# A change to a kernel

A Trainium2 kernel in raw Bass. Each change is traced through the code before it is run; then its result is given, and at the end why.

## The inputs

From the reference program:

~~~python
kernel_name = 'mk_decoder_preln_d1_seqx_r8_1b7959'
~~~

The reference program's inputs, by name, type and shape:

~~~text
x: float32 [128, 64, 128]
ctx_1024: float32 [128, 64, 128]
L0_attn_wq: float32 [128, 128]
L0_attn_bq: float32 [128]
L0_attn_wk: float32 [128, 128]
L0_attn_bk: float32 [128]
L0_attn_wv: float32 [128, 128]
L0_attn_bv: float32 [128]
L0_attn_wo: float32 [128, 128]
L0_attn_bo: float32 [128]
L0_xattn_Wq: float32 [128, 128]
L0_xattn_bq: float32 [128]
L0_xattn_Wk: float32 [128, 128]
L0_xattn_bk: float32 [128]
L0_xattn_Wv: float32 [128, 128]
L0_xattn_bv: float32 [128]
L0_xattn_Wo: float32 [128, 128]
L0_xattn_bo: float32 [128]
L0_ffn_norm_scale: float32 [128]
L0_ffn_w_router: float32 [8, 128]
L0_ffn_w_up: float32 [8, 512, 128]
L0_ffn_w_down: float32 [8, 128, 256]
~~~

## The kernel

This version passes the check below. Parts that the changes do not touch are left out, as marked.

~~~python
from contextlib import ExitStack
import math
import concourse.bass as bass
from concourse import mybir
F32, BF16 = mybir.dt.float32, mybir.dt.bfloat16
I32, U32 = mybir.dt.int32, mybir.dt.uint32
ALU = mybir.AluOpType
ACT = mybir.ActivationFunctionType
AX = mybir.AxisListType
P = 128
B, L, E, H = 128, 64, 128, 16
D = E // H
D1 = D + 1
T = B * L
NT = T // P
GT = 4
NG = NT // GT
GW = GT * P
NE, HID, TOPK = 8, 256, 2
LAGS = 5
NPAIR = NE * (NE - 1) // 2
NPW = 32
NXI = NPAIR
XS = NXI // 2
UNROLL = 8
NX = 8
AHEAD = 5
PACK = 4
W_E = 2 * HID + 2 * E
ROW = E + 7
DEST, EXPERT, GATE, SLOPE, MEAN = E, E + 1, E + 3, E + 5, E + 6
NTAB = 4
BATCHES = [(0, 4), (4, 4), (8, 4), (12, 3), (15, 1)]
NB = len(BATCHES)
MAXB = max(ng for _, ng in BATCHES) * GT
SEL_SCORED, SEL_GAP, SEL_PICKED = 6, 9, 15
NSORT = 16
LN_EPS, ATT_EPS, RMS_EPS = 1e-5, 1e-6, 1e-6
DIAG_PARTS = [(0, 8), (8, 14), (14, 16)]
HEADS = [(0, 6), (6, 11), (11, 16)]
def need(eng, sem, count):
    if not (isinstance(count, int) and count <= 0):
        eng.wait_ge(sem, count)
def bcast_rows(ap, rows, width):
    return bass.AP(ap.tensor, 0, [[0, rows], [1, width]])
def build(nc, x, ctx_t, ctx_r, wqkv_p, b_all, wo, wq2, wk2, wv2t, wo2, bq2, bk2, bv2, scale, w_router, w_up, w_down,
          tri, stri, ident, iota, dest, walk, place, out):
    with ExitStack() as ctx:
        def sb(name, shape, dt=F32):
            return ctx.enter_context(nc.sbuf_tensor(name, shape, dt))
        def sem(name):
            return ctx.enter_context(nc.semaphore(name))
        def sems(name, n):
            return [sem(f"{name}{i}") for i in range(n)]
        gram_d = nc.dram_tensor("gram_d", (B * L * 2 * L,), F32).ap()
        prob_d = nc.dram_tensor("prob_d", (B * 2 * L,), F32).ap()
        xs_d = nc.dram_tensor("xs_d", (T, ROW), F32).ap()
# ... lines 58 to 81 left out
        NBIAS = 5 * E
# ... lines 83 to 88 left out
        X = sb("X", [P, NT, E])
# ... lines 90 to 101 left out
        R = sb("R", [P, H, D1, D])
# ... lines 103 to 123 left out
        vr_e, mr_e, nb_e, power2 = sb("vr_e", [P, NT]), sb("mr_e", [P, NT]), sb("nb_e", [P, NT]), sb("power2", [P, 2, GT])
        xs = sb("xs", [P, NT, ROW])
        xrT = sb("xrT", [P, GW])
        rev = sb("rev", [P, NE])
        picked = sb("picked", [P, NT, NPW], BF16)
        top, first = sb("top", [P, TOPK, NT]), sb("first", [P, TOPK, NT])
        gap, gap_e, gap_s = (sb(n, [P, NT]) for n in ("gap", "gap_e", "gap_s"))
        used = [sb(f"used{i}", [P, NPAIR]) for i in range(2)]
        rank = sb("rank", [P, NT])
# ... lines 133 to 151 left out
        class Selection:
            def __init__(self, p):
                def tile(at, width):
                    first_col = (p * (7 * NE + 2 * NPAIR) + at) * MAXB
                    return shared[:, first_col:first_col + width * MAXB].rearrange("p (m w) -> p m w", m=MAXB)
                self.equal, self.cand, self.masked = (tile(i * NE, NE) for i in range(3))
                self.chosen = [tile((3 + i) * NE, NE) for i in range(TOPK)]
                self.either = tile(5 * NE, 2 * NE).rearrange("p m (c e) -> p m c e", c=2)
                self.pos, self.mine = tile(7 * NE, NPAIR), tile(7 * NE + NPAIR, NPAIR)
        selection = [Selection(p) for p in range(2)]
        pair_row = shared[:, 0:NT * NPAIR].rearrange("p (t c) -> p t c", c=NPAIR)
        PAIRS = NSORT // 2
        def halves(ap, *dims):
            names = " ".join("abcd"[:len(dims)])
            return ap.bitcast(BF16).rearrange(f"p ({names}) -> p {names}", **dict(zip("abcd", dims)))
        is_low = [halves(shared[:, i * PAIRS * P:(i + 1) * PAIRS * P], PAIRS, P, 2) for i in range(2)]
        SORT = 2 * PAIRS * P
# ... lines 169 to 171 left out
        row_t = R[:].rearrange("p h e d -> p (h e d)")[:, NSORT * NT:NSORT * NT + P]
        xg = [shared[:, i * ROW:(i + 1) * ROW] for i in range(NX)]
        yg = [shared[:, NX * ROW + i * E:NX * ROW + (i + 1) * E] for i in range(NX)]
        LATE = NX * (ROW + E)
        xgT = [shared[:, LATE + i * 2 * P:LATE + (i + 1) * 2 * P] for i in range(2)]
# ... lines 177 to 183 left out
        bank = [ctx.enter_context(nc.psum_tensor(f"bank{i}", [P, 512], F32)) for i in range(8)]
# ... lines 185 to 206 left out
        e_root, e_nb, e_vr, e_ms = sem("e_root"), sem("e_nb"), sem("e_vr"), sem("e_ms")
        f_xr, f_tr, f_xT, f_sc = (sem(n) for n in ("f_xr", "f_tr", "f_xT", "f_sc"))
        f_sel = sems("f_sel", 2)
        s_exp, s_cnt, s_pos, s_used, s_mine, s_slot, s_go = (
            sem(n) for n in ("s_exp", "s_cnt", "s_pos", "s_used", "s_mine", "s_slot", "s_go"))
        s_gate, s_ready = sem("s_gate"), sem("s_ready")
        xs_out = sem("xs_out")
        cleared, made, w_scaled = sem("cleared"), sem("made"), sem("w_scaled")
        o_low, o_tile, o_part, o_whole, o_mm = (sem(n) for n in ("o_low", "o_tile", "o_part", "o_whole", "o_mm"))
# ... lines 216 to 225 left out
        def settle(eng):
            eng.sem_inc(settled, 1)
        def grp(n, i=None):
            if i is None:
                return n, n % 2, n // 2
            return 2 * i + n, n % 2, i + n // 2
        FIRST, LAST = -2, NG + 1
        def slots(eng, slot):
            for n in range(FIRST, 4):
                slot(n, None)
            with eng.Fori(2, (NG - 2) // 2) as i:
                slot(0, i)
                slot(1, i)
            for n in range(NG - 2, LAST + 1):
                slot(n, None)
        def stage(n, i, shift):
            if i is None and not 0 <= n + shift < NG:
                return None
            return grp(n + shift, i)
        def pairs(eng, count, body):
            body(0)
            with eng.Fori(1, count) as i:
                body(i)
        def cross_slots(slot):
            for n in range(-1, NG + 6):
                slot(n)
        def cross_stage(n, shift):
            return grp(n + shift) if 0 <= n + shift < NG else None
        def batch_stage(n, shift):
            for b, (g, ng) in enumerate(BATCHES):
                if g + ng - 1 == n + shift:
                    return b, GT * g, GT * ng
            return None
        def expert_stage(n, i, shift):
            j, m = n + shift, NXI + n + shift
            if i is None:
                return (j, m - XS, m % NX, m // NX) if -XS <= j < NT else None
            return UNROLL * i + j, UNROLL * i + m - XS, m % NX, UNROLL // NX * i + m // NX
        def new_pair(j):
            return [((2 * (j + XS) + h) % NX, (2 * (j + XS) + h) // NX) for h in range(2)]
        def expert_slots(eng, slot):
            for n in range(-XS - 2, UNROLL):
                slot(n, None)
            with eng.Fori(1, NT // UNROLL - 1) as i:
                for n in range(UNROLL):
                    slot(n, i)
            for n in range(NT - UNROLL, NT + 1):
                slot(n, None)
        dyn = bass.ds
        block = ctx.enter_context(nc.Block())
        @block.sync
        def _(sp):
            def x_load(i):
                for k in range(2):
                    need(sp, x_in[k], i * 16)
                    sp.dma_start(X[:, bass.ds((2 * i + k) * GT, GT), :],
                                 x[:, bass.ds((2 * i + k) * GT, GT), :]).then_inc(x_in[k], 16)
            x_load(0)
            n_w = 0
# ... lines 285 to 292 left out
            assert n_w == N_W
            with sp.Fori(1, NG // 2) as i:
                x_load(i)
            for k in range(2):
                sp.dma_start(ct[k][:], ctx_t[:, k * GW:(k + 1) * GW]).then_inc(ct_in[k], 16)
            def gram_store(g, p, r):
                sp.wait_ge(d_gd, g + 1)
                settle(sp)
                need(sp, gram_out[p], 16 * r)
                sp.dma_start(bass.AP(gram_d.tensor, g * (GT * P * 2 * L), [[2 * L, P], [P * 2 * L, GT], [1, 2 * L]]),
                             gd[p][:].rearrange("p t a b -> p t (a b)")).then_inc(gram_out[p], 16)
            def gram_and_context(i):
                for k in range(2):
                    g, p, r = grp(k, i)
                    gram_store(g, p, r)
                    sp.wait_ge(d_k, g + 1)
                    sp.dma_start(ct[p][:], ctx_t[:, bass.ds((g + 2) * GW, GW)]).then_inc(ct_in[p], 16)
            def diagonals(first, last):
                for k in range(2):
                    sp.wait_ge(gram_out[k], 16 * last // 2)
                a, n = first * 2 * GT, (last - first) * 2 * GT
                sp.dma_start(diag[a:a + n], bass.AP(gram_d.tensor, a * L * 2 * L, [[L * 2 * L, n], [2 * L + 1, L], [1, L]])
                             ).then_inc(diag_in, 16)
            for first, last in DIAG_PARTS[:-1]:
# ... lines 317 to 320 left out
                diagonals(first, last)
            for g in (NG - 2, NG - 1):
                gram_store(*grp(g))
            diagonals(*DIAG_PARTS[-1])
            def ctx_load(g, p, r):
                sp.dma_start(ct[p][:], ctx_r[:, dyn(g * GW, GW)]).then_inc(ct_in[p], 16)
            def circ_load(g, p, r):
                for h in range(2):
                    src = bass.AP(prob_d.tensor, g * (GT * 2 * 2 * L) + (h * 2 * L + 1), [[1, L], [2 * 2 * L, GT], [1, L]])
                    sp.dma_start(circ[p][h * L:(h + 1) * L, :, h * L:(h + 1) * L], src).then_inc(circ_in[p], 16)
            sp.wait_ge(d_k, NG)
            for g in range(2):
                ctx_load(*grp(g))
            sp.wait_ge(mean_ch, MEAN_STEPS)
            sp.dma_start(bass.AP(prob_d.tensor, 0, [[2 * L, P], [1, 2 * L]]), prob2[:].rearrange("p a l -> p (a l)")
                         ).then_inc(prob_out, 16)
            sp.wait_ge(prob_out, 16)
            sp.wait_ge(circ_0, 2)
            for g in range(2):
                circ_load(*grp(g))
            def row_store(b, t, m):
                sp.wait_ge(f_xr, t + m)
                sp.wait_ge(e_ms, 2 * b + 2)
                sp.wait_ge(s_gate, 2 * b + 3)
                sp.dma_start(bass.AP(xs_d.tensor, t * P * ROW, [[ROW, P], [P * ROW, m], [1, ROW]]),
                             xs[:, t:t + m, :]).then_inc(xs_out, 16)
            for g in range(NG - 2):
                sp.wait_ge(e_v, g + 1)
                ctx_load(*grp(g + 2))
                sp.wait_ge(e_y, g + 1)
                circ_load(*grp(g + 2))
                if g < NE // 2:
                    own = slice(2 * g, 2 * g + 2)
                    sp.dma_start(w_up_s[:, own], w_up[:, own]).then_inc(w_in, 16)
                    sp.dma_start(w_down_s[:, own], w_down[:, own]).then_inc(w_in, 16)
                b = batch_stage(g, -6)
                if b:
                    row_store(*b)
            for g in range(NG - 2, NG + 6):
                b = batch_stage(g, -6)
                if b:
                    row_store(*b)
        @block.gpsimd
        def _(pool):
            pool.memset(bias3[:], 0.0).then_inc(padded, 1)
            pool.memset(vo3[:], 0.0).then_inc(padded, 1)
            pool.memset(ones3[:], 1.0).then_inc(setup, 1)
            pool.memset(power[:], -0.5).then_inc(setup, 1)
            for k in range(2):
                pool.memset(v9[k][:], 1.0).then_inc(setup, 1)
            pool.memset(ones_f[:], 1.0).then_inc(setup, 1)
            pool.memset(e_pad[:], 0.0).then_inc(made, 1)
            pool.memset(zero[:], 0.0).then_inc(made, 1)
            pool.memset(power2[:], -0.5).then_inc(made, 1)
            pool.memset(used[0][:], 0.0).then_inc(s_used, 1)
            pool.wait_ge(setup, 5)
            def rstd(g, p, stats, seen, ve, ve_sem, rs, rs_sem, mr, mr_sem, nb, nb_sem, normed):
# ... lines 378 to 403 left out
            def slot(n, i):
                a0, a1, c = stage(n, i, 2), stage(n, i, 1), stage(n, i, -1)
                if a1:
                    outer_product(*a1, 0)
                if a0:
                    rstd(a0[0], a0[1], mv_a, a_mv, ve_a, a_ve, rs_a, a_rs, mr_a, a_mr, nb_a, a_nb, a_xh)
                if a1:
                    outer_product(*a1, 1)
                    outer_product(*a1, 2)
                if c:
                    rstd(c[0], c[1], mv_c, c_mv, ve_c, c_ve, rs_c, c_rs, mr_c, c_mr, nb_c, c_nb, d_xh)
                if a1:
                    outer_product(*a1, 3)
            slots(pool, slot)
            for k in range(2):
                nc.gpsimd.memset(circ[k][:], 0.0).then_inc(circ_0, 1)
            def cross_slot(n):
                e = cross_stage(n, 0)
                if e:
                    g, p, r = e
                    own = slice(GT * g, GT * g + GT)
                    pool.wait_ge(e_mv, GT * g + GT)
                    nc.gpsimd.tensor_scalar(vv_e[:, 0, own], mv_e[:, own, 1], 1.0 + RMS_EPS, LN_EPS * RMS_EPS, ALU.mult, ALU.add
                                            ).then_inc(e_ve, 1)
                    nc.gpsimd.tensor_scalar(vv_e[:, 1, own], mv_e[:, own, 1], 1.0, LN_EPS, ALU.mult, ALU.add
                                            ).then_inc(e_ve, 1)
                    pool.wait_ge(e_ve, 2 * g + 2)
                    nc.gpsimd.tensor_tensor(rs_e[:, :, own], vv_e[:, :, own], power2[:], ALU.pow).then_inc(e_rs, 1)
                    pool.wait_ge(e_rs, g + 1)
                    nc.gpsimd.tensor_tensor(mr_e[:, own], mv_e[:, own, 0], rs_e[:, 0, own], ALU.mult).then_inc(e_mr, 1)
                    pool.wait_ge(e_mr, g + 1)
                    nc.gpsimd.tensor_scalar(nb_e[:, own], mr_e[:, own], -1.0, None, ALU.mult).then_inc(e_nb, 1)
            cross_slots(cross_slot)
            def gather(m):
                q = m % NX
                if m >= NXI + NX:
                    pool.wait_ge(yg_out[(m - NXI) % NX], 16 * ((m - NXI) // NX))
                elif m >= NX:
                    pool.wait_ge(x_tr, (m - NX) // 2 + 1)
                    pool.wait_ge(x_eq, 2 * ((m - NX) // 2) + 2)
                rows = row_u[:, NT + m:NT + m + 1] if m < NXI else row_u[:, m - NXI:m - NXI + 1]
                nc.gpsimd.indirect_dma_start(xg[q], None, xs_d[:, :], bass.IndirectOffsetOnAxis(ap=rows, axis=0)
                                             ).then_inc(xg_in[q], 16)
            def write_rows(j):
                q = j % NX
                pool.wait_ge(x_y, XS + j + 1)
                settle(pool)
                nc.gpsimd.indirect_dma_start(
                    out[:, :], bass.IndirectOffsetOnAxis(ap=xg[(NXI + j) % NX][:, DEST:DEST + 1].bitcast(U32), axis=0),
                    yg[q], None).then_inc(yg_out[q], 16)
            pool.wait_ge(xs_out, 16 * NB)
            pool.wait_ge(r_idx, 1)
            settle(pool)
            for m in range(NXI):
                gather(m)
            for j in range(AHEAD):
                gather(NXI + j)
            for j in range(NT):
                if j + AHEAD < NT:
                    gather(NXI + j + AHEAD)
                write_rows(j)
            for q in range(NX):
                pool.wait_ge(yg_out[q], 16 * NT // NX)
        @block.scalar
        def _(act):
            def a_evac_xT(g, p, r):
                act.wait_ge(a_tr, g + 1)
                need(act, a_proj, GT * g)
                nc.scalar.activation(xT[:], bank[0][:], ACT.Copy).then_inc(a_xT, 1)
            def a_evac_proj(g, p, r, k):
                t = GT * g + k
                act.wait_ge(a_proj, t + 1)
                need(act, a_f, t - 1)
                nc.scalar.activation(ex[k % 2][:], bank[1][:, 0:2 * E], ACT.Relu, scale=-1.0).then_inc(a_pev, 1)
                nc.scalar.activation(rl[k % 2][:], bank[1][:, 0:2 * E], ACT.Relu).then_inc(a_pev, 1)
                need(act, a_outer, t - 1)
                nc.scalar.activation(v9[k % 2][:, :, 0:D], bank[1][:, 2 * E:3 * E].rearrange("p (h d) -> p h d", h=H),
                                     ACT.Copy).then_inc(a_pev, 1)
                act.wait_ge(a_pev, 3 * t + 1)
                nc.scalar.activation(ex[k % 2][:], ex[k % 2][:], ACT.Exp, scale=-1.0).then_inc(a_ex, 1)
            def norm(g, p, rs, nb, nb_sem, dst, dst_sem):
                act.wait_ge(nb_sem, g + 1)
                for k in range(GT):
                    nc.scalar.activation(dst[:, k, :], X[:, bass.ds(GT * g + k, 1), :].rearrange("p a b -> p (a b)"),
                                         ACT.Identity, bias=nb[p][:, k:k + 1], scale=rs[p][:, k:k + 1]).then_inc(dst_sem, 1)
            def slot(n, i):
                a0, a1, c, d = (stage(n, i, s) for s in (2, 1, -1, -2))
                if a1:
                    a_evac_xT(*a1)
                if a1:
                    a_evac_proj(*a1, 0)
                if d:
                    g, p, r = d
                    need(act, d_tr, g)
                    norm(g, p, rs_c, nb_c, c_nb, xh2, d_xh)
                if c:
                    act.wait_ge(c_tr, c[0] + 1)
                    need(act, c_y, c[0])
                    nc.scalar.activation(oT[:], bank[5][:], ACT.Copy).then_inc(c_oT, 1)
                if a1:
                    a_evac_proj(*a1, 1)
                if d:
                    act.wait_ge(d_k, d[0] + 1)
                    need(act, d_gram, d[0])
                    nc.scalar.activation(k2T[:], bank[7][:], ACT.Identity, bias=bk2_s[:, 0:1]).then_inc(d_kT, 1)
                    act.wait_ge(d_tr, d[0] + 1)
                    need(act, d_q, d[0])
                    nc.scalar.activation(x2T[:], bank[5][:], ACT.Copy).then_inc(d_xT, 1)
                if a1:
                    a_evac_proj(*a1, 2)
                if a0:
                    g, p, r = a0
                    need(act, a_tr, g)
                    norm(g, p, rs_a, nb_a, a_nb, xh, a_xh)
                if d:
                    act.wait_ge(d_q, d[0] + 1)
                    nc.scalar.activation(q2T[:], bank[7][:], ACT.Identity, bias=bq2_s[:, 0:1]).then_inc(d_qT, 1)
                if a1:
                    a_evac_proj(*a1, 3)
                if d:
                    g, p, r = d
                    act.wait_ge(d_gram, g + 1)
                    need(act, gram_out[p], 16 * r)
                    nc.scalar.activation(gd[p][:], bank[6][:, 0:GT * L].rearrange("p (t l) -> p t l", t=GT)
                                         .unsqueeze(2).broadcast_to([P, GT, 2, L]), ACT.Copy).then_inc(d_gd, 1)
            slots(act, slot)
            act.wait_ge(mean_ch, MEAN_EXP)
            nc.scalar.activation(prob[:], scores[:], ACT.Exp, bias=neg_max[:, 0:1]).then_inc(prob_e, 1)
            act.wait_ge(fold_mm, 1)
            nc.scalar.activation(wvo_s[:], bank[1][:, 0:E], ACT.Copy).then_inc(fold_w, 1)
            def cross_slot(n):
                v, m, f, s = cross_stage(n, 1), cross_stage(n, -1), cross_stage(n, -2), batch_stage(n, -5)
                if f:
                    g = f[0]
                    act.wait_ge(f_tr, g + 1)
                    need(act, f_sc, g)
                    nc.scalar.activation(xrT[:], bank[3][:], ACT.Copy).then_inc(f_xT, 1)
                if s:
                    b, t, w = s
                    act.wait_ge(f_sel[b % 2], SEL_PICKED * (b // 2) + SEL_GAP)
                    nc.scalar.activation(gap_e[:, t:t + w], gap[:, t:t + w], ACT.Exp).then_inc(s_exp, 1)
                if m:
                    g, p, r = m
                    act.wait_ge(e_nb, g + 1)
                    for t in range(GT * g, GT * g + GT):
                        nc.scalar.activation(xs[:, t, 0:E], X[:, t, :], ACT.Identity, bias=nb_e[:, t:t + 1],
                                             scale=rs_e[:, 0, t:t + 1]).then_inc(f_xr, 1)
                    if g == 0:
                        act.wait_ge(made, 2)
                    act.wait_ge(f_xr, GT * g + GT)
                    nc.scalar.activation(X[:, GT * g:GT * g + GT, :].rearrange("p t e -> p (t e)"),
                                         zero[:, 0:1].broadcast_to([P, GW]), ACT.Copy).then_inc(cleared, 1)
                if v:
                    g, p, r = v
                    act.wait_ge(e_v, g + 1)
                    need(act, e_y, g - 1)
                    nc.scalar.activation(u[p][:].rearrange("p t e -> p (t e)"), bank[0][:], ACT.Copy).then_inc(e_u, 1)
                if n == 6:
                    act.wait_ge(w_in, N_W + 16 * NE)
                    nc.scalar.activation(w_up_s, w_up_s, ACT.Copy, scale=scale_s[:, 0:1]).then_inc(w_scaled, 1)
            cross_slots(cross_slot)
            for b in range(NT // NSORT):
                act.wait_ge(o_tile, b + 1)
                need(act, o_mm, b - 1)
                nc.scalar.activation(is_row[b % 2][:, :, 0], is_tile[b % 2], ACT.Copy, scale=row_of).then_inc(o_part, 1)
            def expert_slot(n, i):
                xt, up, ht = (expert_stage(n, i, k) for k in (2, 1, 0))
                if xt:
                    j, t, q, r = xt
                    p, new = n % 2, i is None and j < 0
                    act.wait_ge(x_tr, t + 1)
                    need(act, x_up, 2 * t - 2)
                    wide = (1 + new) * P
# ... lines 577 to 595 left out
        def _(dve):
# ... lines 597 to 599 left out
                def step(ins):
                    nonlocal n
                    n += 1
                    ins.then_inc(bias_ch, 1)
                    dve.wait_ge(bias_ch, n)
# ... lines 605 to 613 left out
            def stats(g, p, st, st_sem, mv, mv_sem, seen, per_group):
                need(dve, mv_sem, GT * g)
                settle(dve)
                for k in range(GT):
                    nc.vector.bn_stats(st[:, k, :], X[:, bass.ds(GT * g + k, 1), :].rearrange("p a b -> p (a b)")
                                       ).then_inc(st_sem, 1)
                dve.wait_ge(st_sem, GT * g + GT)
                need(dve, seen, per_group * (g - 1))
                settle(dve)
                for k in range(GT):
                    nc.vector.bn_aggr(mv[p][:, k, :], st[:, k, :]).then_inc(mv_sem, 1)
            def stats_e(g):
                need(dve, e_mv, GT * g)
                for k in range(GT):
                    nc.vector.bn_stats(st_e[:, k, :], X[:, GT * g + k, :]).then_inc(e_st, 1)
                dve.wait_ge(e_st, GT * g + GT)
                for k in range(GT):
                    nc.vector.bn_aggr(mv_e[:, GT * g + k, :], st_e[:, k, :]).then_inc(e_mv, 1)
            def times_q(g, p, r, k):
                t = GT * g + k
                need(dve, b_red, t)
                for c, (lo, hi) in enumerate(HEADS):
                    n_h = hi - lo
                    dve.wait_ge(b_run, 3 * t + c + 1)
# ... lines 638 to 645 left out
            def slot(n, i):
                a0, a1, b, c = (stage(n, i, s) for s in (2, 1, 0, -1))
                if b:
                    times_q(*b, 0)
                if c:
                    g, p, r = c
                    dve.wait_ge(b_red, GT * g + GT)
                    need(dve, c_on, g)
                    nc.vector.tensor_scalar(den[:], nd[p][:, :, :, D].rearrange("p t h -> p (t h)"), ATT_EPS, None, ALU.add
                                            ).then_inc(c_den, 1)
                    dve.wait_ge(c_den, 2 * g + 1)
                    nc.vector.reciprocal(rden[:], den[:]).then_inc(c_den, 1)
                    dve.wait_ge(c_den, 2 * g + 2)
                    need(dve, c_tr, g)
                    nc.vector.tensor_tensor(
                        on[:].rearrange("p t (h d) -> p (t h) d", h=H), nd[p][:, :, :, 0:D].rearrange("p t h d -> p (t h) d"),
                        rden[:].unsqueeze(2).broadcast_to([P, GT * H, D]), ALU.mult).then_inc(c_on, 1)
                if b:
                    times_q(*b, 1)
                if a0:
                    g, p, r = a0
                    dve.wait_ge(x_in[p], 16 * r + 16)
                    stats(g, p, st_a, a_st, mv_a, a_mv, a_nb, 1)
                if i is None and n == FIRST:
                    split_biases()
                if b:
                    times_q(*b, 2)
                if c:
                    g, p, r = c
                    dve.wait_ge(c_y, g + 1)
                    dve.wait_ge(a_xh, GT * g + GT)
                    xg = X[:, bass.ds(GT * g, GT), :]
                    nc.vector.tensor_tensor(xg, xg, bank[6][:].rearrange("p (t e) -> p t e", t=GT), ALU.add
                                            ).then_inc(c_x1, 1)
                    dve.wait_ge(c_x1, c[0] + 1)
                    stats(c[0], c[1], st_c, c_st, mv_c, c_mv, c_nb, 1)
                if b:
                    times_q(*b, 3)
            slots(dve, slot)
            dve.wait_ge(w_in, N_W)
            nc.vector.tensor_copy(xs[:, :, DEST:DEST + 1].bitcast(U32), dest_s[:].unsqueeze(2)).then_inc(s_gate, 1)
            nc.vector.tensor_copy(bv2_wide[:], bv2_s[:, 0:1].broadcast_to([P, P])).then_inc(fold_wide, 1)
            nc.vector.tensor_scalar(wr_s[:], wr_s[:], scale_s[:, 0:1], None, ALU.mult).then_inc(setup, 1)
# ... lines 689 to 700 left out
                def step(ins):
                    nonlocal n
                    n += 1
                    ins.then_inc(fold_ch, 1)
                    dve.wait_ge(fold_ch, n)
# ... lines 706 to 716 left out
            def mean_step(ins, wait=True):
                nonlocal n
                n += 1
                ins.then_inc(mean_ch, 1)
                if wait:
                    dve.wait_ge(mean_ch, n)
            dve.wait_ge(diag_in, 16 * len(DIAG_PARTS))
            mean_step(nc.vector.tensor_reduce(mean_all[:], diag.rearrange("p t l -> p l t"), AX.X, ALU.add))
            mean_step(nc.vector.tensor_scalar(mean[:], mean_all[:], 1.0 / E, None, ALU.mult))
# ... lines 726 to 743 left out
            mean_step(nc.vector.reciprocal(prob_r[:], prob_sum[:]))
            falling = bass.AP(prob[:].tensor, L - 1, [[L, P], [0, 2], [-1, L - 1]])
            mean_step(nc.vector.tensor_scalar(prob2[:, :, 1:L], falling, prob_r[:, 0:1], None, ALU.mult), False)
            mean_step(nc.vector.tensor_scalar(prob2[:, :, 0:1], prob[:, 0:1].unsqueeze(1).broadcast_to([P, 2, 1]),
                                              prob_r[:, 0:1], None, ALU.mult), False)
            assert n == MEAN_STEPS
            def tiles(ap, m, w):
                return ap.unsqueeze(1).broadcast_to([P, m, w])
            def each(ap, m, w):
                return ap.unsqueeze(2).broadcast_to([P, m, w])
            def first_choice(b, t, m):
                at, chain, sel = SEL_PICKED * (b // 2), f_sel[b % 2], selection[b % 2]
                own = slice(t, t + m)
                sc = bank[4 + 2 * (b % 2)][:, 0:m * NE].rearrange("p (m e) -> p m e", e=NE)
                dve.wait_ge(f_sc, (t + m) // GT)
                nc.vector.tensor_reduce(top[:, 0, own], sc, AX.X, ALU.max).then_inc(chain, 1)
                dve.wait_ge(chain, at + 1)
                nc.vector.tensor_tensor(sel.equal[:, 0:m], sc, each(top[:, 0, own], m, NE), ALU.is_equal).then_inc(chain, 1)
                dve.wait_ge(chain, at + 2)
                nc.vector.tensor_tensor(sel.cand[:, 0:m], sel.equal[:, 0:m], tiles(rev[:], m, NE), ALU.mult).then_inc(chain, 1)
                dve.wait_ge(chain, at + 3)
                nc.vector.tensor_reduce(first[:, 0, own], sel.cand[:, 0:m], AX.X, ALU.max).then_inc(chain, 1)
                dve.wait_ge(chain, at + 4)
                nc.vector.tensor_tensor(sel.chosen[0][:, 0:m], tiles(rev[:], m, NE), each(first[:, 0, own], m, NE), ALU.is_equal
                                        ).then_inc(chain, 1)
            def second_choice(b, t, m):
                at, chain, sel = SEL_PICKED * (b // 2), f_sel[b % 2], selection[b % 2]
                own = slice(t, t + m)
                sc = bank[4 + 2 * (b % 2)][:, 0:m * NE].rearrange("p (m e) -> p m e", e=NE)
                dve.wait_ge(chain, at + 5)
                nc.vector.scalar_tensor_tensor(sel.masked[:, 0:m], sel.chosen[0][:, 0:m], -3e38, sc, ALU.mult, ALU.add).then_inc(chain, 1)
                dve.wait_ge(chain, at + SEL_SCORED)
                nc.vector.tensor_reduce(top[:, 1, own], sel.masked[:, 0:m], AX.X, ALU.max).then_inc(chain, 1)
                dve.wait_ge(chain, at + 7)
                nc.vector.tensor_tensor(sel.equal[:, 0:m], sel.masked[:, 0:m], each(top[:, 1, own], m, NE), ALU.is_equal).then_inc(chain, 1)
                nc.vector.tensor_tensor(gap[:, own], top[:, 1, own], top[:, 0, own], ALU.subtract).then_inc(chain, 1)
                dve.wait_ge(chain, at + 8)
                nc.vector.tensor_tensor(sel.cand[:, 0:m], sel.equal[:, 0:m], tiles(rev[:], m, NE), ALU.mult).then_inc(chain, 1)
                dve.wait_ge(chain, at + 10)
                nc.vector.tensor_reduce(first[:, 1, own], sel.cand[:, 0:m], AX.X, ALU.max).then_inc(chain, 1)
                dve.wait_ge(chain, at + 11)
                nc.vector.tensor_tensor(sel.chosen[1][:, 0:m], tiles(rev[:], m, NE), each(first[:, 1, own], m, NE), ALU.is_equal
                                        ).then_inc(chain, 1)
            def pairs_of_rows(b, t, m):
                at, chain, sel = SEL_PICKED * (b // 2), f_sel[b % 2], selection[b % 2]
                own = slice(t, t + m)
                nc.vector.tensor_scalar(xs[:, own, EXPERT:EXPERT + TOPK], first[:, :, own].rearrange("p c m -> p m c"),
                                        -1.0, float(NE), ALU.mult, ALU.add).then_inc(chain, 1)
                dve.wait_ge(chain, at + 12)
                nc.vector.tensor_tensor(sel.either[:, 0:m], sel.chosen[0][:, 0:m].unsqueeze(2).broadcast_to([P, m, 2, NE]),
                                        sel.chosen[1][:, 0:m].unsqueeze(2).broadcast_to([P, m, 2, NE]), ALU.add).then_inc(chain, 1)
                g, ng = t // GT, m // GT
                dve.wait_ge(e_rs, g + ng)
                nc.vector.tensor_tensor(vr_e[:, own], vv_e[:, 0, own], rs_e[:, 0, own], ALU.mult).then_inc(e_vr, 1)
                dve.wait_ge(chain, at + 14)
                other = bass.AP(sel.either.tensor, sel.either.offset + 1, [list(sel.either.ap[0]), [2 * NE, m], [1, NPW // NE], [1, NE]])
                nc.vector.tensor_tensor(
                    picked[:, own, :].rearrange("p t (d e) -> p t d e", e=NE),
                    sel.either[:, 0:m, 0, :].unsqueeze(2).broadcast_to([P, m, NPW // NE, NE]), other, ALU.mult).then_inc(chain, 1)
                dve.wait_ge(e_vr, b + 1)
                nc.vector.scalar_tensor_tensor(xs[:, own, SLOPE], rs_e[:, 1, own], 1.0, vr_e[:, own], ALU.add, ALU.mult
                                               ).then_inc(e_ms, 1)
                nc.vector.tensor_copy(xs[:, own, MEAN], mv_e[:, own, 0]).then_inc(e_ms, 1)
            def slots_of_rows(b, t, m):
                own = slice(t, t + m)
                p = b % 2
                sel = selection[p]
                counts = bank[5 + 2 * p]
                dve.wait_ge(s_cnt, b + 1)
                dve.wait_ge(s_used, b + 1)
                nc.vector.tensor_tensor(sel.pos[:, 0:m], counts[:, 0:m * NPAIR].rearrange("p (t c) -> p t c", t=m),
                                        tiles(used[p][:], m, NPAIR), ALU.add).then_inc(s_pos, 1)
                nc.vector.tensor_tensor(used[1 - p][:], used[p][:], counts[:, m * NPAIR:(m + 1) * NPAIR], ALU.add
                                        ).then_inc(s_used, 1)
                dve.wait_ge(s_exp, b + 1)
                nc.vector.tensor_scalar(gap_s[:, own], gap_e[:, own], 1.0, None, ALU.add).then_inc(s_go, 1)
                dve.wait_ge(s_pos, b + 1)
                nc.vector.tensor_tensor(sel.mine[:, 0:m], picked[:, own, 0:NPAIR], sel.pos[:, 0:m], ALU.mult).then_inc(s_mine, 1)
                gates = xs[:, own, GATE:GATE + TOPK]
                dve.wait_ge(s_go, b + 1)
                nc.vector.reciprocal(gates[:, :, 0], gap_s[:, own]).then_inc(s_gate, 1)
                dve.wait_ge(s_mine, b + 1)
                nc.vector.tensor_reduce(rank[:, own], sel.mine[:, 0:m], AX.X, ALU.add).then_inc(s_slot, 1)
                dve.wait_ge(s_gate, 2 * b + 2)
                nc.vector.tensor_tensor(gates[:, :, 1], gap_e[:, own], gates[:, :, 0], ALU.mult).then_inc(s_gate, 1)
            def cross_slot(n):
                e = cross_stage(n, 0)
                for shift, part in ((-6, slots_of_rows), (-5, pairs_of_rows), (-4, second_choice), (-3, first_choice)):
                    b = batch_stage(n, shift)
                    if b:
                        part(*b)
                if e:
                    g, p, r = e
                    dve.wait_ge(e_y, g + 1)
                    xx = X[:, GT * g:GT * g + GT, :]
                    nc.vector.tensor_tensor(xx, xx, bank[2][:].rearrange("p (t e) -> p t e", t=GT), ALU.add).then_inc(e_x2, 1)
                    dve.wait_ge(e_x2, g + 1)
                    stats_e(g)
            cross_slots(cross_slot)
            n = 0
            def r_step(ins, wait=True):
                nonlocal n
                n += 1
                ins.then_inc(r_ch, 1)
                if wait:
                    dve.wait_ge(r_ch, n)
            dve.wait_ge(s_used, NB + 1)
            r_step(nc.vector.tensor_tensor(cnt_m[:], sums_of, used[NB % 2][:].unsqueeze(1).broadcast_to([P, NTAB, NPAIR]), ALU.mult))
            r_step(nc.vector.tensor_reduce(sums[:], cnt_m[:], AX.X, ALU.add))
            start, end_a, end_b, end_x = (sums[:, j:j + 1] for j in range(NTAB))
            r_step(nc.vector.tensor_copy(at_i[:], start), False)
            r_step(nc.vector.tensor_scalar(wide_f[:, 0:NPAIR], pair_of, start, None, ALU.mult))
            assert n == START_READY
            r_step(nc.vector.tensor_scalar(at_s[:], at_i[:], 7, None, ALU.arith_shift_right))
# ... lines 858 to 860 left out
            assert n == TILE_READY
            dve.wait_ge(s_slot, NB)
            dve.wait_ge(r_mm, 1)
            r_step(nc.vector.tensor_tensor(
# ... lines 865 to 870 left out
            for b in range(NT // NSORT):
                own = slice(b * NSORT, (b + 1) * NSORT)
                def pairs_by(ap, width):
                    return ap[:, own].rearrange("p (a k) -> p a k", k=2).unsqueeze(2).broadcast_to([P, PAIRS, width, 2])
                def column(width):
                    return iota2[:, 0:width, :].unsqueeze(1).broadcast_to([P, PAIRS, width, 2])
                need(dve, o_part, b - 1)
                nc.vector.tensor_tensor(is_tile[b % 2], column(NT), pairs_by(high, NT), ALU.is_equal).then_inc(o_tile, 1)
# ... lines 879 to 891 left out
            r_step(nc.vector.scalar_tensor_tensor(off_f[:], tile_f[:], -float(P), start, ALU.mult, ALU.add), False)
            for j, by in enumerate((step_a, step_b, step_code, end_a, end_b)):
                r_step(nc.vector.tensor_scalar(begun[:, j, :], first_pos, start, by, ALU.is_ge, ALU.mult), False)
            assert n == BEGUN_READY
# ... lines 896 to 916 left out
            r_step(nc.vector.tensor_scalar(item_x[:], live_x[:], 1.0, None, ALU.subtract))
            dve.wait_ge(cleared, NG)
            def expert_slot(n, i):
                up, down = (expert_stage(n, i, k) for k in (1, -1))
# ... lines 921 to 972 left out
            expert_slots(dve, expert_slot)
        @block.tensor
        def _(pe):
            def mm(o, l, r, start=True, stop=True):
                return nc.tensor.matmul(o, l, r, start=start, stop=stop, skip_group_check=True)
            def transposes(o, src):
                for k in range(GT):
                    last = nc.tensor.transpose(o[:, k * P:(k + 1) * P], src[:, k, :], id_s[:])
                return last
            def running_sums(g, p, r, k):
                t = GT * g + k
                pe.wait_ge(a_outer, t + 1)
                for c, (lo, hi) in enumerate(HEADS):
                    need(pe, b_mul, 3 * (t - 1) + c + 1)
                    mm(bank[2 + c][:, 0:(hi - lo) * D1 * D], tri_s[:], outer[k][:, lo:hi].rearrange("p h e d -> p (h e d)")
                       ).then_inc(b_run, 1)
            def project(g, p, r, k):
                t = GT * g + k
                if k == 0:
                    pe.wait_ge(a_xT, g + 1)
                need(pe, a_pev, 3 * t)
                mm(bank[1][:, 0:3 * E], ones3[:], b_qkv, True, False)
                mm(bank[1][:, 0:3 * E], xT[:, k * P:(k + 1) * P], wqkv[:], False, True).then_inc(a_proj, 1)
            def slot(n, i):
# ... lines 997 to 1046 left out
                if d:
# ... lines 1048 to 1051 left out
                    else:
                        pe.wait_ge(c_x1, min(g + 2, NG))
                    for k in range(GT):
                        for h in range(2):
# ... lines 1056 to 1058 left out
            pe.wait_ge(const_in, 48)
            slots(pe, slot)
            pe.wait_ge(w_in, N_W)
            pe.wait_ge(a_pev, 3 * NT)
            pe.wait_ge(b_mul, 3 * NT)
            pe.wait_ge(fold_wide, 1)
            mm(bank[1][:, 0:E], wv2t_s[:], wo2_s[:])
            mm(bank[2][:, 0:E], ones3[:], b_o2, True, False)
            mm(bank[2][:, 0:E], bv2_wide[:], wo2_s[:], False, True).then_inc(fold_mm, 1)
            pe.wait_ge(mean_ch, MEAN_READY)
            mm(bank[0][:, 0:L], ones_f[:], mean[:]).then_inc(mean_mm, 1)
            pe.wait_ge(mean_ch, MEAN_READY + 1)
            pe.wait_ge(fold_w, 1)
            pe.wait_ge(fold_ch, 9)
            def cross_slot(n):
                v, e, f, s = cross_stage(n, 1), cross_stage(n, 0), cross_stage(n, -2), batch_stage(n, -5)
                if f:
                    g, p, r = f
                    pe.wait_ge(f_xr, GT * g + GT)
                    need(pe, f_xT, g)
                    for k in range(GT):
                        last = nc.tensor.transpose(bank[3][:, k * P:(k + 1) * P], xs[:, GT * g + k, 0:E], id_s[:])
                    last.then_inc(f_tr, 1)
                if e:
                    g, p, r = e
                    pe.wait_ge(e_u, g + 1)
                    pe.wait_ge(circ_in[p], 32 * r + 32)
                    need(pe, e_x2, g)
                    for k in range(GT):
                        last = mm(bank[2][:, k * P:(k + 1) * P], circ[p][:, k, :], u[p][:, k, :])
                    last.then_inc(e_y, 1)
                if v:
                    g, p, r = v
                    pe.wait_ge(ct_in[p], 16 * (NG // 2 + 1) + 16 * r)
                    need(pe, e_u, g)
                    mm(bank[0][:], ones3[:], b_vo, True, False)
                    for k in range(GT):
                        last = mm(bank[0][:, k * P:(k + 1) * P], ct[p][:, k * P:(k + 1) * P], wvo_s[:], False, k == GT - 1)
                    last.then_inc(e_v, 1)
                if f:
                    g, p, r = f
                    pe.wait_ge(f_xT, g + 1)
                    b, at = next((b, GT * (g - gb)) for b, (gb, ng) in enumerate(BATCHES) if gb <= g < gb + ng)
                    if at == 0:
                        need(pe, f_sel[b % 2], SEL_PICKED * (b // 2 - 1) + SEL_SCORED)
                    for k in range(GT):
                        last = mm(bank[4 + 2 * (b % 2)][:, (at + k) * NE:(at + k + 1) * NE], xrT[:, k * P:(k + 1) * P], wr_s[:])
                    last.then_inc(f_sc, 1)
                if s:
                    b, t, m = s
                    counts = bank[5 + 2 * (b % 2)]
                    pe.wait_ge(f_sel[b % 2], SEL_PICKED * (b // 2) + SEL_PICKED)
                    need(pe, s_used, b)
                    mm(counts[:, 0:m * NPAIR], stri_b[:], picked[:, t:t + m, 0:NPAIR], True, False)
                    for k in range(m):
                        last = mm(counts[:, (k + 1) * NPAIR:(m + 1) * NPAIR], ones_b[:],
                                  picked[:, t + k:t + k + 1, 0:NPAIR].broadcast_to([P, m - k, NPAIR]), False, k == m - 1)
                    last.then_inc(s_cnt, 1)
            pe.wait_ge(setup, 11)
            cross_slots(cross_slot)
            pe.wait_ge(r_ch, START_READY)
            mm(bank[0][:, 0:NPAIR], ones_f[0:NPAIR, :], wide_f[0:NPAIR, 0:NPAIR]).then_inc(r_mm, 1)
            pe.wait_ge(r_ch, TILE_READY)
            mm(bank[2][:, 0:NXI], ones_f[0:NPAIR, :], wide_f[0:NPAIR, NPAIR:2 * NPAIR]).then_inc(r_mm, 1)
            for b in range(NT // NSORT):
# ... lines 1124 to 1134 left out
            pe.wait_ge(r_ch, MASK_READY)
            nc.tensor.transpose(bank[6][:, 0:P], new_mask[:], id_s[:]).then_inc(r_mm, 1)
            packs = [None, None, None]
            def load_experts(which, at):
                packs[which] = nc.tensor.value_load(pack_i[0:1, dyn(at, 1)], min_val=0, max_val=(NE * NE) ** PACK - 1)
            def weights(n, i, shift, h, first, width):
                j = n + shift
                if i is None and j < 0:
                    at = NEW_EXPERT[2 * (j + XS) + h] * W_E + first
                    return w_s[:, at:at + width]
                which, k = divmod(n % UNROLL + shift + 1, PACK) if n >= 0 else divmod(n + shift + 1, PACK)
                expert = (packs[which] >> (6 * k + 3 * h)) & (NE - 1)
                return w_s[:, first:][:, dyn(expert * W_E, width)]
            def expert_slot(n, i):
                tr, up, ht, down = (expert_stage(n, i, k) for k in (2, 1, 0, -1))
# ... lines 1150 to 1158 left out
                if tr:
                    j, t, q, r = tr
                    new = i is None and j < 0
                    need(pe, x_xT, t)
                    for h, (qq, rr) in enumerate(new_pair(j) if new else [(q, r)]):
                        pe.wait_ge(xg_in[qq], 16 * rr + 16)
                        last = nc.tensor.transpose(bank[0][:, h * P:(h + 1) * P], xg[qq][:, 0:E], id_s[:])
                    last.then_inc(x_tr, 1)
                if up:
# ... lines 1168 to 1174 left out
                if ht:
# ... lines 1176 to 1178 left out
                    for k in range(4):
                        last = nc.tensor.transpose(bank[5][:, k * P:(k + 1) * P],
                                                   hid[p][k // 2][:, k % 2 * P:(k % 2 + 1) * P], id_s[:])
                    last.then_inc(x_ht, 1)
# ... lines 1183 to 1196 left out
def pair_walk():
    pairs = [(e, (e + d) % NE) for d in range(1, NE // 2 + 1) for e in range(NE if d < NE // 2 else NE // 2)]
    index = {frozenset(pair): c for c, pair in enumerate(pairs)}
    walk = []
    for e in range(NE - 1):
# ... lines 1202 to 1205 left out
    for last, now in zip(walk, walk[1:]):
        gone, = last - now
        new, = now - last
        h = held[-1].index(gone)
        held.append([new if k == h else e for k, e in enumerate(held[-1])])
        fresh.append(h)
    return [index[pair] for pair in walk], held, fresh
PAIR_AT, HELD, FRESH = pair_walk()
NEW_EXPERT = [held[h] for held, h in zip(HELD, FRESH)]
START_READY = 4
TILE_READY = START_READY + 4
ROWS_READY = TILE_READY + 9
BEGUN_READY = ROWS_READY + 6
MASK_READY = BEGUN_READY + 5
PACK_READY = MASK_READY + 3 + PACK
N_W = 16 * 16
MEAN_READY = 2
MEAN_EXP = MEAN_READY + 4 + LAGS + 4
MEAN_STEPS = MEAN_EXP + 4
_NAMES = ("x", "ctx_t", "ctx_r", "wqkv_p", "b_all", "wo", "wq2", "wk2", "wv2t", "wo2", "bq2", "bk2", "bv2", "scale",
# ... lines 1226 to 1237 left out
    before = np.zeros((NPAIR + 1, NPAIR))
    for k, pair in enumerate(PAIR_AT):
        before[k + 1:, pair] = 1
    def ends(k, h):
        return next((m for m in range(k + 1, NPAIR) if FRESH[m] == h), NPAIR)
# ... lines 1243 to 1274 left out
def kernel(**inputs):
# ... lines 1276 to 1281 left out
    args = [nc.dram_tensor(f"in_{n}", arrays[n].shape, _mybir.dt.from_np(arrays[n].dtype), kind="ExternalInput").ap()
            for n in _NAMES]
    out = nc.dram_tensor("out_x", (T, E), F32, kind="ExternalOutput").ap()
# ... lines 1285 to 1289 left out
~~~

## The check

Each version is built for the chip and then run in the instruction-level simulator with its race detector on. The run must end, and the outputs must be finite and agree with the reference within bounds. A version can fail by a data race, a semaphore race, a deadlock, NaN or inf, wrong values, a read of memory that it has not written, or a refusal by the build. The simulator fills memory that was never written with NaN and refuses most reads of bytes that still belong to an earlier tile.

## Change 1, to the kernel above

~~~diff
--- before.py
+++ after.py
@@ -30,7 +30,12 @@
 ROW = E + 7
 DEST, EXPERT, GATE, SLOPE, MEAN = E, E + 1, E + 3, E + 5, E + 6
 NTAB = 4
-BATCHES = [(0, 4), (4, 4), (8, 4), (12, 3), (15, 1)]
+BATCHES = [(0, 3), (3, 3), (6, 3), (9, 3), (12, 2), (14, 2)]
+CHOICE = [5, 8, 11, 14, 15, 17]
+PAIRED = [6, 9, 12, 15, 16, 17]
+COUNTED = [6, 9, 12, 15, 16, 17]
+RANKED = [7, 10, 13, 16, 16, 18]
+STORED = [8, 9, 10, 11, 12, 13]
 NB = len(BATCHES)
 MAXB = max(ng for _, ng in BATCHES) * GT
 SEL_SCORED, SEL_GAP, SEL_PICKED = 6, 9, 15
@@ -247,15 +252,12 @@
             with eng.Fori(1, count) as i:
                 body(i)
         def cross_slots(slot):
-            for n in range(-1, NG + 6):
+            for n in range(-1, NG + 3):
                 slot(n)
         def cross_stage(n, shift):
             return grp(n + shift) if 0 <= n + shift < NG else None
-        def batch_stage(n, shift):
-            for b, (g, ng) in enumerate(BATCHES):
-                if g + ng - 1 == n + shift:
-                    return b, GT * g, GT * ng
-            return None
+        def batches_at(slots, n):
+            return [(b, GT * g, GT * ng) for b, (g, ng) in enumerate(BATCHES) if slots[b] == n]
         def expert_stage(n, i, shift):
             j, m = n + shift, NXI + n + shift
             if i is None:
@@ -338,12 +340,14 @@
             sp.wait_ge(circ_0, 2)
             for g in range(2):
                 circ_load(*grp(g))
-            def row_store(b, t, m):
-                sp.wait_ge(f_xr, t + m)
+            def row_store(g):
+                b = next(b for b, (gb, ng) in enumerate(BATCHES) if gb <= g < gb + ng)
+                t = GT * g
+                sp.wait_ge(f_xr, t + GT)
                 sp.wait_ge(e_ms, 2 * b + 2)
                 sp.wait_ge(s_gate, 2 * b + 3)
-                sp.dma_start(bass.AP(xs_d.tensor, t * P * ROW, [[ROW, P], [P * ROW, m], [1, ROW]]),
-                             xs[:, t:t + m, :]).then_inc(xs_out, 16)
+                sp.dma_start(bass.AP(xs_d.tensor, t * P * ROW, [[ROW, P], [P * ROW, GT], [1, ROW]]),
+                             xs[:, t:t + GT, :]).then_inc(xs_out, 16)
             for g in range(NG - 2):
                 sp.wait_ge(e_v, g + 1)
                 ctx_load(*grp(g + 2))
@@ -353,13 +357,10 @@
                     own = slice(2 * g, 2 * g + 2)
                     sp.dma_start(w_up_s[:, own], w_up[:, own]).then_inc(w_in, 16)
                     sp.dma_start(w_down_s[:, own], w_down[:, own]).then_inc(w_in, 16)
-                b = batch_stage(g, -6)
-                if b:
-                    row_store(*b)
-            for g in range(NG - 2, NG + 6):
-                b = batch_stage(g, -6)
-                if b:
-                    row_store(*b)
+                if g in STORED:
+                    row_store(STORED.index(g))
+            for g in range(len(STORED), NG):
+                row_store(g)
         @block.gpsimd
         def _(pool):
             pool.memset(bias3[:], 0.0).then_inc(padded, 1)
@@ -451,7 +452,7 @@
                 nc.gpsimd.indirect_dma_start(
                     out[:, :], bass.IndirectOffsetOnAxis(ap=xg[(NXI + j) % NX][:, DEST:DEST + 1].bitcast(U32), axis=0),
                     yg[q], None).then_inc(yg_out[q], 16)
-            pool.wait_ge(xs_out, 16 * NB)
+            pool.wait_ge(xs_out, 16 * NG)
             pool.wait_ge(r_idx, 1)
             settle(pool)
             for m in range(NXI):
@@ -532,16 +533,12 @@
             act.wait_ge(fold_mm, 1)
             nc.scalar.activation(wvo_s[:], bank[1][:, 0:E], ACT.Copy).then_inc(fold_w, 1)
             def cross_slot(n):
-                v, m, f, s = cross_stage(n, 1), cross_stage(n, -1), cross_stage(n, -2), batch_stage(n, -5)
+                v, m, f = cross_stage(n, 1), cross_stage(n, -1), cross_stage(n, -2)
                 if f:
                     g = f[0]
                     act.wait_ge(f_tr, g + 1)
                     need(act, f_sc, g)
                     nc.scalar.activation(xrT[:], bank[3][:], ACT.Copy).then_inc(f_xT, 1)
-                if s:
-                    b, t, w = s
-                    act.wait_ge(f_sel[b % 2], SEL_PICKED * (b // 2) + SEL_GAP)
-                    nc.scalar.activation(gap_e[:, t:t + w], gap[:, t:t + w], ACT.Exp).then_inc(s_exp, 1)
                 if m:
                     g, p, r = m
                     act.wait_ge(e_nb, g + 1)
@@ -558,7 +555,10 @@
                     act.wait_ge(e_v, g + 1)
                     need(act, e_y, g - 1)
                     nc.scalar.activation(u[p][:].rearrange("p t e -> p (t e)"), bank[0][:], ACT.Copy).then_inc(e_u, 1)
-                if n == 6:
+                for b, t, w in batches_at(PAIRED, n):
+                    act.wait_ge(f_sel[b % 2], SEL_PICKED * (b // 2) + SEL_GAP)
+                    nc.scalar.activation(gap_e[:, t:t + w], gap[:, t:t + w], ACT.Exp).then_inc(s_exp, 1)
+                if n == NG + 2:
                     act.wait_ge(w_in, N_W + 16 * NE)
                     nc.scalar.activation(w_up_s, w_up_s, ACT.Copy, scale=scale_s[:, 0:1]).then_inc(w_scaled, 1)
             cross_slots(cross_slot)
@@ -828,10 +828,6 @@
                 nc.vector.tensor_tensor(gates[:, :, 1], gap_e[:, own], gates[:, :, 0], ALU.mult).then_inc(s_gate, 1)
             def cross_slot(n):
                 e = cross_stage(n, 0)
-                for shift, part in ((-6, slots_of_rows), (-5, pairs_of_rows), (-4, second_choice), (-3, first_choice)):
-                    b = batch_stage(n, shift)
-                    if b:
-                        part(*b)
                 if e:
                     g, p, r = e
                     dve.wait_ge(e_y, g + 1)
@@ -839,6 +835,10 @@
                     nc.vector.tensor_tensor(xx, xx, bank[2][:].rearrange("p (t e) -> p t e", t=GT), ALU.add).then_inc(e_x2, 1)
                     dve.wait_ge(e_x2, g + 1)
                     stats_e(g)
+                for slots_of, part in ((RANKED, slots_of_rows), (PAIRED, pairs_of_rows), (CHOICE, first_choice),
+                                       (CHOICE, second_choice)):
+                    for batch in batches_at(slots_of, n):
+                        part(*batch)
             cross_slots(cross_slot)
             n = 0
             def r_step(ins, wait=True):
@@ -1071,7 +1071,7 @@
             pe.wait_ge(fold_w, 1)
             pe.wait_ge(fold_ch, 9)
             def cross_slot(n):
-                v, e, f, s = cross_stage(n, 1), cross_stage(n, 0), cross_stage(n, -2), batch_stage(n, -5)
+                v, e, f = cross_stage(n, 1), cross_stage(n, 0), cross_stage(n, -2)
                 if f:
                     g, p, r = f
                     pe.wait_ge(f_xr, GT * g + GT)
@@ -1104,8 +1104,7 @@
                     for k in range(GT):
                         last = mm(bank[4 + 2 * (b % 2)][:, (at + k) * NE:(at + k + 1) * NE], xrT[:, k * P:(k + 1) * P], wr_s[:])
                     last.then_inc(f_sc, 1)
-                if s:
-                    b, t, m = s
+                for b, t, m in batches_at(COUNTED, n):
                     counts = bank[5 + 2 * (b % 2)]
                     pe.wait_ge(f_sel[b % 2], SEL_PICKED * (b // 2) + SEL_PICKED)
                     need(pe, s_used, b)
~~~

### Trace

1. The hunks, in order.
 - Constants: `BATCHES` becomes six batches, groups 0-2, 3-5, 6-8, 9-11, 12-13, 14-15. The slot lists `CHOICE`, `PAIRED`, `COUNTED`, `RANKED`, `STORED` are new. NB goes from 5 to 6 and MAXB from 16 to 12.
 - `cross_slots` runs n = -1..18 instead of -1..21. `batches_at` replaces `batch_stage`.
 - SP: `row_store` goes group by group, reading `xs` and writing `xs_d`, with 16 `xs_out` increments of 16.
 - Pool: the final wait on `xs_out` becomes `16 * NG`.
 - ACT: the gap `Exp` moves to the end of the slot, and the `w_up_s` scaling moves to n = 18.
 - DVE: the four batch parts move after the `e` part and are driven by the lists, in the order RANKED, PAIRED, CHOICE (first), CHOICE (second).
 - PE: the counting matmuls (banks 5 and 7) are driven by `COUNTED`.

2. Sizes. Does a smaller MAXB break a tile? `Selection` tiles have `m=MAXB` = 12 and the largest m is 3·4 = 12, so they fit. The score columns reach 12·8 = 96 in bank 4 or 6. The counts reach (12+1)·28 = 364 fp32, under the 512 of a bank. The `shared` area shrinks in use. Closed.

3. Scores before choice. PE does group g's `f` at n = g+2, so the last groups 2, 5, 8, 11, 13, 15 finish at n = 4, 7, 10, 13, 15, 17. `CHOICE` is 5, 8, 11, 14, 15, 17. `dve.wait_ge(f_sc, (t + m) // GT)` asks for 3, 6, 9, 12, 14, 16. For b=4 at n = 15, DVE does its `e` part for group 15 first, so PE can pass `e_y` and then do group 13's scores. Nothing circular there.

4. Is bank 4 or 6 rewritten too early? The first matmul of batch b waits for `SEL_PICKED * (b // 2 - 1) + SEL_SCORED`. Batch 2 starts with group 6 at n = 8 and needs `f_sel[0]` ≥ 6, which b=0 gives at n = 5. Batch 4 starts at n = 14 and needs 21, given by b=2 at n = 11. Batch 5 starts at n = 16 and needs `f_sel[1]` ≥ 21, given by b=3 at n = 14. The sixth increment belongs to `sel.masked`, the last reader of the scores, so the reuse is ordered.

5. The chain count per batch: first choice gives 1-5, second choice 6-12 (with `gap` as 9), pairs 13-15. This equals SEL_PICKED = 15. Same-parity batches must not interleave: b=0 pairs at 6 and b=2 chooses at 11; b=2 pairs at 12 and b=4 chooses at 15; b=1 pairs at 9 and b=3 chooses at 14; b=3 pairs at 15 and b=5 chooses at 17. Good in the lists.

6. First trip, b=0. DVE at n = 5 does both choices. At n = 6 `pairs_of_rows` brings `f_sel[0]` to 15. PE at n = 6, after its `e` and `f` work, meets `pe.wait_ge(f_sel[b % 2], ... + SEL_PICKED)` = 15 and counts, so `s_cnt` = 1. ACT at n = 6 needs 9 and gives `s_exp` = 1. DVE at n = 7 runs `slots_of_rows`, which waits for `s_cnt` ≥ 1 and `s_used` ≥ 1. This works.

7. Middle trip, b=3: choice at 14, pairs and counting at 15, ranking at 16. PE counting waits for `f_sel[1]` ≥ 30 (b//2 = 1), which pairs gives at n = 15, and `s_used` ≥ 3, which ranking b=1 gives at n = 10. `s_cnt` reaches 4. This works too.

8. The row stores. With g = 8..13 SP stores groups 0-5, then 6-15. Group 3 at g = 11 waits for `e_ms` ≥ 4 and `s_gate` ≥ 5, that is b=1 paired at 9 and ranked at 10. Before that store SP has issued the loads up to group 13, and DVE at n = 10 needs only group 10's. The starting `s_gate` of 1 comes from the DEST copy, so 2b+3 is right. The EXPERT columns are written before `e_ms` on the same engine, and `f_xr` covers columns 0-127. The total 16·16 matches Pool's wait. No trouble from these stores.

9. The last batches, where several lists share a slot. At n = 16 `RANKED = [7, 10, 13, 16, 16, 18]` holds both b=3 and b=4, and `PAIRED = [6, 9, 12, 15, 16, 17]` holds b=4. In which order does DVE issue them? The outer loop is `for slots_of, part in ((RANKED, slots_of_rows), (PAIRED, pairs_of_rows), ...)`, so it issues `slots_of_rows(3)`, `slots_of_rows(4)`, and only then `pairs_of_rows(4)`.
 - `slots_of_rows(4)` begins with `dve.wait_ge(s_cnt, b + 1)`, a wait for 5.
 - `s_cnt` is incremented once per batch on PE; b=0..3 leave 4. The fifth is for b=4 at `COUNTED` 16.
 - That PE work waits for `f_sel[0]` ≥ 15·2 + 15 = 45.
 - After the choices of b=4 at n = 15, `f_sel[0]` is 30 + 12 = 42. Increments 43-45 are issued only in `pairs_of_rows(4)`, behind the blocked wait in the DVE stream.
 Could another engine raise `f_sel`? All its printed increments are in the three DVE parts. Could batch 5's count supply the fifth `s_cnt`? It is issued after batch 4's on PE, which is itself blocked. So DVE waits for PE and PE for DVE.

10. n = 17, for completeness: `PAIRED[5]` and `CHOICE[5]` are both 17, and the loop puts pairs first. `pairs_of_rows(5)` holds a wait for `f_sel[1]` ≥ 42, while the choices that raise it stand behind it. A second cycle of the same kind, which is never reached.

11. ACT's moves. The `Exp` for b=4 at n = 16 needs `f_sel[0]` ≥ 39, which is met by 42. The `w_up_s` scaling at n = 18 lies inside the new range and waits for all `w_in` loads. For b=5 at n = 17 ACT would need 39 on `f_sel[1]` and would stand still as a consequence of step 9.

12. Is any race met before n = 16? `counts` reuse is held by `need(pe, s_used, b)`: b=2 needs 2, reached only after b=0's `pos` read and its `used` update. The `sel` tiles of one parity are written and read by DVE, and the next user begins after the chain waits; PE reads `picked`, which has its own columns per batch. `gap`, `gap_e`, `rank` and `top` are also per-column. The body of `rstd` and parts of the expert phase are not printed, but the change does not touch them. No race shows.

13. Weighing. The cycle of step 9 depends only on issue order within the DVE stream and on fixed counts, so it occurs on every schedule: DVE at `s_cnt` ≥ 5, PE at `f_sel[0]` ≥ 45. The ordering at n = 17 would be the next. The forecast is a hang in cross slot 16, before any output row is written.

Verdict before the run: it deadlocks (chance of passing: 2 in 100).

### Result

The version deadlocked.

~~~text
DeadlockException: Deadlock detected!
simulate(): machine quiescent with 5 timeline(s) still parked — deadlock:
  Core 0: PE waits for DVE, DVE waits for PE.
  The program has branches, so an instruction said to be still to come may never run.
  Core 0: PE is stuck at I-7484 (EventSemaphore, just before kernel.py:977): f_sel0 (Sem178) is 42 and must be >= 45. DVE I-4779 (TensorScalarPtr, kernel.py:790) would add 1, but comes 8 instructions after I-4766, where DVE is stuck; 2 more instructions would add to it.
  Core 0: DVE is stuck at I-4766 (EventSemaphore, just before kernel.py:814): s_cnt (Sem181) is 4 and must be >= 5. PE I-7493 (Matmult, kernel.py:977) would add 1, but comes 9 instructions after I-7484, where PE is stuck; 1 more instruction would add to it.
  Core 0: ACT is stuck at I-2773 (EventSemaphore, just before kernel.py:541): f_tr (Sem175) is 15 and must be >= 16. PE I-7499 (Matmult, kernel.py:1080) would add 1, but comes 14 instructions after I-7484, where PE is stuck.
  Core 0: SP is stuck at I-364 (EventSemaphore, just before kernel.py:349): e_ms (Sem173) is 8 and must be >= 10. DVE I-4787 (TensorScalarPtr, kernel.py:804) would add 1, but comes 12 instructions after I-4766, where DVE is stuck; 3 more instructions would add to it.
  Core 0: PL is stuck at I-1159 (EventSemaphore, just before kernel.py:446): xs_out (Sem189) is 192 and must be >= 256. SP I-365 (DMACopy, kernel.py:349) would add 16, but comes 1 instruction after I-364, where SP is stuck; 3 more instructions would add to it.
~~~

## Trying a fix

Step 9 found this: DVE, in `slots_of_rows(4)`, wants `s_cnt` 5 and has 4, while PE wants `f_sel0` 45 and has 42, the rest standing in `pairs_of_rows(4)` behind DVE. Step 10 names the twin at slot 17. The repair is to issue each batch's parts in dependency order.

~~~diff
--- before.py
+++ after.py
@@ -836,6 +836,6 @@
                     dve.wait_ge(e_x2, g + 1)
                     stats_e(g)
-                for slots_of, part in ((RANKED, slots_of_rows), (PAIRED, pairs_of_rows), (CHOICE, first_choice),
-                                       (CHOICE, second_choice)):
+                for slots_of, part in ((CHOICE, first_choice), (CHOICE, second_choice), (PAIRED, pairs_of_rows),
+                                       (RANKED, slots_of_rows)):
                     for batch in batches_at(slots_of, n):
                         part(*batch)
~~~

At slot 16 `pairs_of_rows(4)` now brings `f_sel[0]` to 45 before DVE waits for `s_cnt` 5, and batch 3 is ranked before batch 4. At slot 17 both choices bring `f_sel[1]` to 42 before the pairs. At slot 15 batch 4 chooses before batch 3 pairs; their parities differ, and PE issues group 13's scores before count 3. All printed counts still match. The main remaining risk is a race in left-out lines that the hang concealed. Chance of passing: 88 in 100.

The patched version passed the check.

The run confirms that the reordered loop ends the hang, and the check finds no further fault. It was not run on a chip. The patch cures the fault and keeps all six batches and the slot lists. It also changes the order between batches: in slot 15 batch 3's pairs now stand behind batch 4's choices, and in slot 16 batch 3's ranking stands behind batch 4's pairs. The same line mends slot 17, so no other place is left.

## Why change 1 failed

The deciding rule comes from the code and the message: a wait that needs an increment behind it in the same stream is never met, also when the dependency runs through another engine. Before the change `batch_stage` gave each batch's four parts four different slots, so the order inside a slot could not put one of a batch's parts ahead of another on which it depends. A chip would hang as well (not run); the Trainium skill's page on debugging hangs lists unsatisfiable semaphore waits as a cause.

The trace in hindsight. The forecast of a hang in slot 16 was right, and step 9 decided it.

Step 11 is false in "ACT would need 39 on `f_sel[1]` and would stand still": at n = 17 ACT's `f` part comes first, so it parks at `act.wait_ge(f_tr, g + 1)`, before that `Exp`. Step 3's "PE can pass `e_y`" is false: PE increments `e_y` and DVE waits for it. PE's own waits there are on `e_u`, `circ_in` and `e_x2`.

Step 10's "of the same kind" holds only for the issue order: the wait in `pairs_of_rows(5)` is for DVE's own later instructions, with no other engine in the cycle. That second cycle was not reached in the failing run. In the patched version it cannot form, since the choices precede the pairs. The failing run bears out step 8's stores up to group 11, as `xs_out` is 192 = 12·16, and the patched version's pass bears out the rest.

To carry over. When stages of a pipeline are scheduled by slot lists, check each slot that holds several parts, of one batch or of several: the loop's issue order on each engine must put every increment ahead of the waits that depend on it, through the other engine too.
